# A change to a kernel

A Trainium2 kernel in Tile. Each change is traced through the code before it is run; then its result is given, and at the end why.

## The inputs

From the reference program:

~~~python
kernel_name = 'mk_cond_resid_d4_seqx_r4_9d0153'
~~~

The reference program's inputs, by name, type and shape:

~~~text
x: float32 [32, 64, 1024]
itok_B_78_3631: int32 [32]
itok_B_0_15: int32 [32]
itok_B_1_14: int32 [32]
itok_B_2_6: int32 [32]
L0_cond_log_dt: float32 [64]
L0_cond_C: float32 [64, 64, 2]
L0_cond_log_A_real: float32 [64, 64]
L0_cond_A_imag: float32 [64, 64]
L0_cond_D: float32 [64]
L1_cond_weight: float32 [16, 1024, 1024]
L2_cond_weight: float32 [16, 1024, 1024]
L3_cond_W_gate: float32 [2752, 1024]
L3_cond_W_up: float32 [2752, 1024]
L3_cond_W_down: float32 [1024, 2752]
L3_cond_A_gate: float32 [1, 16, 16, 1024]
L3_cond_B_gate: float32 [1, 16, 2752, 16]
L3_cond_A_up: float32 [1, 16, 16, 1024]
L3_cond_B_up: float32 [1, 16, 2752, 16]
L3_cond_A_down: float32 [1, 16, 16, 2752]
L3_cond_B_down: float32 [1, 16, 1024, 16]
~~~

## The kernel

This version passes the check below. Parts that the changes do not touch are left out, as marked.

~~~python
import math
from contextlib import ExitStack
import concourse.bass as bass
import concourse.tile as tile
from concourse import mybir
from concourse._compat import with_exitstack
F32 = mybir.dt.float32
I32 = mybir.dt.int32
AF = mybir.ActivationFunctionType
ALU = mybir.AluOpType
PE = mybir.EngineType.PE
SP = mybir.EngineType.SP
POOL = mybir.EngineType.Pool
P = 128
B, H, L = 32, 64, 1024
NS = 64
KT = L // P
NCK = 4
BC = B // NCK
TC = BC * H
F = 2752
FM = F // (2 * P)
FH = FM * P
REST = P // 2
BLOCKS = ((0, FM // 2), (FM // 2, FM))
MB = FM // 2
EARLY = 16
FIRST_LOADS = 8
ROTATING = 9
HA = 4
SEG = 3
TH = TC // 2
KH = KT // 2
R = 16
S = 32
NE = 16
NPIECE = 2 * BC
STEPS = 5
AT_GATED, AT_DOWN = 4, 5
GROUPS = (4, 4, 8, 8, 8, 8, 8, 8, 8)
HG = max(GROUPS)
LQ = 32
KROW = P + L
TWO_PI = 2.0 * math.pi
MAGIC = 1.5 * 2.0**23
# ... lines 46 to 50 left out
PI_IN = 3.1415925
CO_LVAL = 0
CO_SEL = CO_LVAL + 2 * LQ
CO_HALF = CO_SEL + LQ
CO_SGN = CO_HALF + 1
CO_POS = CO_SGN + 1
CO_R = CO_POS + KT
CO_OFF = CO_R + 1
CO_BM = CO_OFF + FM + 1
CO_N = CO_BM + 2 * H
@with_exitstack
def kernel_body(
# ... lines 63 to 79 left out
    bgu: bass.AP,
    bd: bass.AP,
    wr: bass.AP,
    wd_rest: bass.AP,
    out: bass.AP,
):
    nc = tc.nc
    cpool = ctx.enter_context(tc.tile_pool(name="cpool", bufs=1))
    xpool = ctx.enter_context(tc.tile_pool(name="xpool", bufs=2))
    wpool = ctx.enter_context(tc.tile_pool(name="wpool", bufs=ROTATING))
    psum = ctx.enter_context(
        tc.tile_pool(name="psum", bufs=8, space=bass.MemoryType.PSUM)
    )
    dpool = ctx.enter_context(
        tc.tile_pool(name="dpool", bufs=1, space=bass.MemoryType.DRAM)
    )
    def ps_tile(name):
        return psum.tile([P, 512], F32, tag="ps", name=name)
    cst = cpool.tile([P, CO_N], F32, tag="cst", name="cst")
    bmask = cst[:, CO_BM : CO_BM + 2 * H]
    def x_tile(c):
        return xpool.tile([P, KT, TC], F32, tag="x", name=f"x{c}")
    ctx.enter_context(tc.manual_schedule(engines={PE}))
# ... lines 103 to 105 left out
    epool = first.enter_context(tc.tile_pool(name="epool", bufs=1, side="right"))
    early = [epool.tile([P, L], F32, tag=f"e{i}", name=f"early{i}") for i in range(EARLY)]
# ... lines 108 to 111 left out
    cd = dpool.tile([NCK - 1, P, H // HA, HA * KT * BC], F32, tag="cd", name="cd")
    ids_sb = cpool.tile([1, 3 * B], I32, tag="ids", name="ids_sb")
    nc.sync.dma_start(ids_sb, ids)
    loads = []
    def layers(c):
        for b in range(c * BC, (c + 1) * BC + 1):
            if b < (c + 1) * BC:
                yield 0, b
            if b > c * BC:
                yield 1, b - 1
    def adapter_id(layer, b, last):
        with ExitStack() as after:
            if len(last) > 3:
                after.enter_context(tc.issue_after(last[-4]))
            return nc.values_load(
                ids_sb[0:1, layer * B + b : layer * B + b + 1],
                engines=[SP],
                min_val=0,
                max_val=NE - 1,
            )
    def load_weight(e, layer, b, kt, own):
        name = f"wa{layer}_{b}_{kt}"
        wt = early.pop(0) if own else wpool.tile([P, L], F32, tag="w", name=name)
        w = (w1, w2)[layer]
        load = nc.sync.dma_start(wt, w[bass.ds(e, 1), kt].rearrange("e p f -> p (e f)"))
        return wt, load.ins
    own = {3 * i + 2 for i in range(len(early))}
    held = {}
    def first_weights():
        rotating = [k for k in range(3 * len(early)) if k not in own][:ROTATING]
        last, at_ = [], None
        for k in sorted([*own, *rotating]):
            layer, b = list(layers(0))[k // KT]
            if at_ != k // KT:
                at_, e = k // KT, adapter_id(layer, b, last)
                last.append(None)
            held[k], last[-1] = load_weight(e, layer, b, k % KT, k in own)
            yield
# ... lines 150 to 164 left out
    before = first_weights()
    def fetch(ha):
        for _ in range(FIRST_LOADS if ha == 0 else 1):
            next(before, None)
    convolution(tc, cst, consts, xt, xf, ssm, lens, xs[0], cd, ps_tile, fetch)
    for _ in before:
        pass
    came = {}
    last_add = []
    def bring(c, quarters):
        if quarters[0] == 0:
            xs.append(x_tile(c))
            with tc.issue_after(done_first[0]):
                nc.sync.dma_start(xs[c], xt[:, c])
        n = H // HA // 4
        for q in quarters:
            t = wpool.tile([P, n * HA, KT * BC], F32, tag="w", name=f"cv{c}_{q}")
            with tc.issue_after(done_first[0]):
                nc.sync.dma_start(
                    t.rearrange("p i k -> p (i k)"),
                    cd[c - 1, :, q * n : (q + 1) * n].rearrange("p g e -> p (g e)"),
                )
            came[q] = t
    def take(c, quarters):
        n = H // 4
        for q in quarters:
            xv = xs[c].rearrange("p k (b h) -> p (k b) h", h=H)[:, :, q * n : (q + 1) * n]
            with tc.issue_after(last_add[-1]):
                nc.vector.tensor_add(xv, xv, came.pop(q).rearrange("p i k -> p k i"))
    il = cpool.tile([P, 3 * NCK], I32, tag="il", name="il")
    nc.sync.dma_start(il, ids_lora)
    rowf = cpool.tile([P, 3 * NCK], F32, tag="rowf", name="rowf")
# ... lines 197 to 199 left out
    rows_half = cpool.tile([P, NCK, 2], I32, tag="rowh", name="rows_half")
    nc.vector.tensor_copy(rows_half.rearrange("p c t -> p (c t)"), rowf[:, NCK:])
    rows = cpool.tile([P, NCK, FM + 1], I32, tag="rows", name="rows")
# ... lines 203 to 210 left out
    ypool = ctx.enter_context(tc.tile_pool(name="ypool", bufs=2, reuse_waits="tile"))
    def adapter(layer, b):
        c, lo = b // BC, (b % BC) * H
# ... lines 214 to 226 left out
        y = ypool.tile([P, 512], F32, tag="y", name=f"y{layer}_{b}")
# ... lines 228 to 230 left out
    def adapters(c):
        for layer, b in layers(c):
            yield adapter(layer, b)
    for _ in adapters(0):
# ... lines 235 to 237 left out
    hpool = ctx.enter_context(tc.tile_pool(name="hpool", bufs=1, reuse_waits="tile"))
    gpool = ctx.enter_context(tc.tile_pool(name="gpool", bufs=2, reuse_waits="tile"))
    def gather(t, table, at_):
        nc.gpsimd.indirect_dma_start(
            out=t,
            out_offset=None,
            in_=table,
            in_offset=bass.IndirectOffsetOnAxis(ap=at_, axis=0),
        )
    def b_rows(c, piece):
        t = gpool.tile([P, 4, P], F32, tag="bgu", name=f"bgu_{c}_{piece}")
        gather(t.rearrange("p g f -> p (g f)"), bgu, rows[:, c, piece : piece + 1])
        return t
    apool = ctx.enter_context(
        tc.tile_pool(name="apool", bufs=MB, side="right", reuse_waits="tile")
    )
    cols = []
    def columns(table, c, n, name):
        raw = gpool.tile([P, BC, n, R], F32, tag="raw", name=f"raw_{name}", bufs=1)
        for b in range(BC):
            with ExitStack() as after:
                if len(cols) > 3:
                    after.enter_context(tc.issue_after(cols[-4]))
                e = nc.values_load(
                    ids_sb[0:1, 2 * B + c * BC + b : 2 * B + c * BC + b + 1],
                    engines=[POOL],
                    min_val=0,
                    max_val=NE - 1,
                )
            load = nc.gpsimd.dma_start(
                raw[:, b], table[bass.ds(e, 1)].rearrange("e p n r -> (e p) n r")
            )
            cols.append(load.ins)
        t = gpool.tile([P, n, BC, R], F32, tag="at", name=f"at_{name}", bufs=1)
        nc.scalar.copy(t, raw.rearrange("p b n r -> p n b r"))
        return t.rearrange("p n b r -> p n (b r)")
    FIRST, SECOND = slice(0, P // 2), slice(P // 2, P)
    tms = {}
    for name in "gu":
        tms[name] = hpool.tile([P, 2 * H], F32, tag=f"tm_{name}", name=f"tm_{name}")
    rest1 = hpool.tile([P, TC], F32, tag="rest1", name="rest1")
    rest2 = hpool.tile([P, 2, TH], F32, tag="rest2", name="rest2")
    def pair(j):
        return slice(2 * R * j, 2 * R * (j + 1))
    def low_rank(at, n, x_of, name):
        ps = ps_tile(f"pl_{name}")[:, : 2 * H]
        for i in range(n):
            x_i = x_of(i)
            for j in range(BC // 2):
                nc.tensor.matmul(
                    ps[pair(j)],
                    at[:, i, pair(j)],
                    x_i[:, 2 * H * j : 2 * H * (j + 1)],
                    start=(i == 0),
                    stop=(i == n - 1),
                )
        return ps
    def low_rank_down(at, acts, name, last):
        v = gpool.tile([P, 2 * H], F32, tag="tv", name=f"tv_{name}", bufs=2)
        ps = low_rank(at, len(acts), lambda i: acts[i], name)
        nc.vector.tensor_mul(v, ps, bmask)
        if last is not None:
            nc.vector.tensor_add(v, v, last)
            for j in range(BC // 2):
                t = rest2[pair(j % 2), j // 2, 2 * H * (j % 2) :][:, : 2 * H]
                nc.vector.tensor_copy(t, v[pair(j)])
        return v
    def expand(bt, name, groups):
        banks = [ps_tile(f"pe{j}_{name}") for j in range(BC // 2)]
        n = max(at_ for _, at_ in groups) + 1
        for g, (table, at_) in enumerate(groups):
            for j, ps in enumerate(banks):
                nc.tensor.matmul(
                    ps[:, at_ * 2 * H : (at_ + 1) * 2 * H],
                    bt[pair(j), g],
                    tms[table][pair(j)],
                    start=(g == 0),
                    stop=True,
                    skip_group_check=True,
                )
        lt = gpool.tile([P, 4, TC], F32, tag="lt", name=f"lt_{name}", bufs=1)
        for j, ps in enumerate(banks):
            nc.scalar.copy(
                lt[:, :n, 2 * H * j : 2 * H * (j + 1)],
                ps[:, : n * 2 * H].rearrange("p (i t) -> p i t", i=n),
            )
        return lt
    def stationary(w, n, name):
        s = gpool.tile([P, 3, KH, P], F32, tag="s", name=f"s_{name}")
        a11, a12, a21, a22 = (w[i][:, k, :n, :] for i in (0, 1) for k in (0, 1))
        s1, s2, s4 = (s[:, i, :n, :] for i in range(3))
        nc.vector.tensor_add(s1, a21, a22)
        nc.vector.tensor_sub(s2, s1, a11)
        nc.vector.tensor_sub(a21, a11, a21)
        nc.vector.tensor_sub(s4, a12, s2)
        return a11, a12, s4, a22, s1, s2, a21
    def moving(b11, b12, b21, b22, t1, t2, t3, t4):
        nc.vector.tensor_sub(t1, b12, b11)
        nc.vector.tensor_sub(t2, b22, t1)
        nc.vector.tensor_sub(t3, b22, b12)
        nc.vector.tensor_sub(t4, b21, t2)
        return b11, b21, b22, t4, t1, t2, t3
    def gated(c, m, xb, between):
        lt = expand(b_rows(c, m), f"{c}_{m}", (("g", 0), ("g", 1), ("u", 2), ("u", 3)))
        lt = lt.rearrange("p (g i) t -> p g i t", g=2)
        cs = []
        for g, w in enumerate((wg, wu)):
            name = f"{c}_{m}_{g}"
            wt = []
            for i in (0, 1):
                t = wpool.tile([P, 2, KH, P], F32, tag="w", name=f"wf{i}_{name}")
                nc.sync.dma_start(t.rearrange("p k s f -> p (k s f)"), w[i, m])
                wt.append(t)
            ws = stationary(wt, KH, name)
            def product(ps, j, start):
                for kt in range(KH):
                    nc.tensor.matmul(
                        ps,
                        ws[j][:, kt, :],
                        xb[j][:, kt, :],
                        start=start and kt == 0,
                        stop=kt == KH - 1,
                        skip_group_check=True,
                    )
            pa, pb, pc = (ps_tile(f"pf{i}_{name}")[:, :TH] for i in range(3))
            cq = gpool.tile([P, 4, TH], F32, tag=f"c{g}", name=f"c_{name}", bufs=1)
            u = gpool.tile([P, TH], F32, tag="u", name=f"u_{name}")
            product(pa, 0, True)
            nc.scalar.copy(u, pa)
            product(pb, 5, True)
            nc.scalar.copy(cq[:, 3], pb)
            nc.vector.tensor_add(u, cq[:, 3], u)
            product(pc, 6, True)
            nc.vector.tensor_add(cq[:, 3], pc, u)
            product(pb, 4, True)
            nc.vector.tensor_add(cq[:, 3], pb, cq[:, 3])
            product(pa, 1, False)
            nc.scalar.copy(cq[:, 0], pa)
            product(pb, 2, False)
            nc.vector.tensor_add(cq[:, 1], pb, u)
            product(pc, 3, False)
            nc.vector.tensor_add(cq[:, 2], pc, u)
            cf = cq.rearrange("p q t -> p (q t)")
            done = nc.vector.tensor_add(cf, cf, lt[:, g].rearrange("p i t -> p (i t)"))
            last_add.append(done.ins)
            cs.append(cq)
            between(2 * m + g)
        act = apool.tile([P, 2, TC], F32, tag="act", name=f"act_{c}_{m}")
        a = act.rearrange("p i (t n) -> p (i t) n", t=2)
        nc.scalar.activation(a, cs[0], AF.Sigmoid)
        nc.vector.tensor_mul(a, a, cs[0])
        nc.vector.tensor_mul(a, a, cs[1])
        return act
    def rest(c):
        bt = b_rows(c, FM)
        for i in range(3):
            wt = wpool.tile([P, KT, P], F32, tag="w", name=f"wr{i}_{c}")
            nc.sync.dma_start(wt.rearrange("p k f -> p (k f)"), wr[i])
            if i == 2:
                lt = expand(bt, f"{c}_rest", (("g", 0), ("u", 1), ("u", 2), ("g", 2)))
                nc.vector.tensor_add(cs[0], pss[0], lt[:, 0])
                nc.vector.tensor_add(cs[1], pss[1], lt[:, 1])
                nc.scalar.activation(rest1, cs[0], AF.Sigmoid)
                nc.vector.tensor_mul(rest1, rest1, cs[0])
                nc.vector.tensor_mul(rest1, rest1, cs[1])
            elif i == 0:
                pss = []
                cr = gpool.tile([P, 3, KH, P], F32, tag="s", name=f"cr_{c}")
                cs = [cr[:, j].rearrange("p k f -> p (k f)") for j in range(3)]
            ps = ps_tile(f"pr{i}_{c}")
            for kt in range(KT):
                nc.tensor.matmul(
                    ps,
                    wt[:, kt, :],
                    xs[c][:, kt, :],
                    start=(kt == 0),
                    stop=(kt == KT - 1),
                )
            pss.append(ps)
        v, up = cs[2], cs[0]
        nc.vector.tensor_add(v, pss[2], lt[:, 2])
        nc.scalar.copy(up[SECOND], v[FIRST])
        a = rest2.rearrange("p i t -> p (i t)")
        nc.gpsimd.memset(a[FIRST], 0.0)
        nc.scalar.activation(a[SECOND], v[SECOND], AF.Sigmoid)
        nc.vector.tensor_mul(a[SECOND], a[SECOND], v[SECOND])
        nc.vector.tensor_mul(a[SECOND], a[SECOND], up[SECOND])
    def prepare(c, name):
        x_c = xs[c]
        at = columns(ag if name == "g" else au, c, KT, f"{name}_{c}")
        ps = low_rank(at, KT, lambda i: x_c[:, i, :], f"{name}_{c}")
        nc.vector.tensor_mul(tms[name], ps, bmask)
        if name == "g":
            return None
        xq = [
            x_c[:, k * KH : (k + 1) * KH, t * TH : (t + 1) * TH]
            for k in (0, 1)
            for t in (0, 1)
        ]
        xd = hpool.tile([P, 7, KH, TH], F32, tag="xd", name=f"xd_{c}")
        for i, q in enumerate((0, 2, 3)):
            nc.scalar.copy(xd[:, 4 + i], xq[q])
        xb = moving(*xq, *(xd[:, i] for i in range(4)))
        return (xd[:, 4], xd[:, 5], xd[:, 6], *xb[3:])
    def ffn(c, xb, others):
# ... lines 443 to 445 left out
        def other(share, of=(2 * FM - STEPS) * AT_GATED + (2 * KH - 3) * AT_DOWN):
            due[0] += share * NPIECE
            while due[1] * of < due[0]:
                next(others, None)
                due[1] += 1
        def between(i):
            if i < STEPS:
                if c + 1 < NCK:
                    if i in (2, 4):
                        take(c + 1, (i - 2, i - 1))
                    if i in (0, 2):
                        bring(c + 1, (i, i + 1))
            else:
                other(AT_GATED)
        rest(c)
        tv = None
        for block, (m0, m1) in enumerate(BLOCKS):
            last = m1 == FM
            n = 2 * MB + (0 if last else 2)
            at = columns(ad[:, block, :, :n], c, n, f"d{block}_{c}")
            acts = []
            for m in range(m0, m1):
                acts.append(gated(c, m, xb, between))
            ins = [act[:, i, :] for i in (0, 1) for act in acts]
            if last:
                wl = gpool.tile([P, 2, 2, L // 2], F32, tag="wl", name=f"wl_{c}", bufs=1)
# ... lines 472 to 477 left out
            else:
                ins += [rest1, rest2.rearrange("p i t -> p (i t)")]
            ab = []
            for i, act in enumerate(acts):
                t3 = apool.tile([P, 4, TH], F32, tag="actd", name=f"actd_{c}_{m0 + i}")
                q = [act[:, h, t * TH : (t + 1) * TH] for h in (0, 1) for t in (0, 1)]
                ab.append(moving(*q, *(t3[:, j] for j in range(4))))
            for h in range(KH):
# ... lines 486 to 493 left out
                for s0 in range(m0, m1, SEG):
                    nt = min(SEG, m1 - s0)
                    end = s0 + nt == m1
                    more = int(end and not last)
                    at_ = s0 + block
                    wt = []
                    for i in (0, 1):
                        t = wpool.tile([P, 2, KH, P], F32, tag="w", name=f"wd{i}_{name}_{s0}")
# ... lines 502 to 510 left out
                    elif end:
                        w = [[wl[:, t, i, h * P : (h + 1) * P] for i in (0, 1)] for t in (0, 1)]
                        tails = {1: (w[0][0], 0), 3: (w[0][1], 0), 4: (w[1][1], 1), 2: (w[1][0], 1)}
                    ws = stationary(wt, nt, f"{name}_{s0}")
                    for j in (0, 5, 6, 4, 1, 3, 2):
                        if end and j in tails:
                            w, t = tails[j]
                            a = rest2[:, t] if last else rest1[:, t * TH : (t + 1) * TH]
                            nc.tensor.matmul(
                                pss[j], w, a, start=False, stop=False, skip_group_check=True
                            )
                        for i in range(nt):
                            m = s0 + i
                            nc.tensor.matmul(
                                pss[j],
                                ws[j][:, i, :],
                                ab[m - m0][j],
                                start=(m == m0 and home[j] % 2 == 0),
                                stop=(m == m1 - 1),
                                skip_group_check=True,
                            )
                    if h == 0 and s0 == m0:
                        tv = low_rank_down(at, ins, f"d{block}_{c}", tv if last else None)
                u = gpool.tile([P, 3, TH], F32, tag="uo", name=f"uo_{name}", bufs=1)
# ... lines 535 to 555 left out
                if not last or h < KH - 3:
# ... lines 557 to 559 left out
    xb = prepare(0, "u")
    for c in range(NCK):
        xb = ffn(c, xb, adapters(c + 1) if c + 1 < NCK else iter(()))
def convolution(tc, cst, consts, xt, xf, ssm, lens, x0, cd, ps_tile, fetch):
    nc = tc.nc
    with ExitStack() as ctx:
        s1 = ctx.enter_context(tc.tile_pool(name="s1", bufs=1))
        s2 = ctx.enter_context(tc.tile_pool(name="s2", bufs=2))
        s3 = ctx.enter_context(tc.tile_pool(name="s3", bufs=3))
        dram = ctx.enter_context(
            tc.tile_pool(name="kdram", bufs=1, space=bass.MemoryType.DRAM)
        )
        par = s1.tile([P, 6, H], F32, tag="par", name="par")
        nc.sync.dma_start(par, ssm)
        nc.sync.dma_start(cst, consts)
        ln = s1.tile([P, B], I32, tag="len", name="ln")
# ... lines 576 to 579 left out
        def small():
            n_small[0] += 1
            return s1.tile([P, H], F32, tag=f"sm{n_small[0]}", name=f"sm{n_small[0]}")
        def col(i):
            return cst[:, i : i + 1]
        def tt(o, a, b, op):
            nc.vector.tensor_tensor(o, a, b, op)
            return o
        def reduced(theta, k):
            nc.vector.tensor_scalar(k, theta, 1.0 / TWO_PI, MAGIC, ALU.mult, ALU.add)
            nc.vector.tensor_scalar(k, k, MAGIC, None, ALU.subtract)
            for part in (C1, C2, C3):
                nc.vector.scalar_tensor_tensor(theta, k, -part, theta, ALU.mult, ALU.add)
            nc.vector.tensor_scalar(theta, theta, PI_IN, -PI_IN, ALU.min, ALU.max)
            return theta
        def cosine(o, r, k):
            nc.scalar.activation(k, r, AF.Abs)
            nc.scalar.activation(o, k, AF.Sin, scale=-1.0, bias=col(CO_HALF))
        def exponential(v):
            n = v.shape[1]
            def new(name, dtype=F32):
                return s1.tile([P, n], dtype, tag=f"ex{name}", name=f"ex{name}")
# ... lines 602 to 618 left out
        def big(g, tag, pool, pairs):
            n = GROUPS[g]
            t = pool.tile([P, (1 + pairs) * HG * LQ], F32, tag=f"b{tag}", name=f"b{tag}{g}")
            if pairs:
                return t[:, : 2 * n * LQ].rearrange("p (i h l) -> p i h l", i=2, h=n)
            return t[:, : n * LQ].rearrange("p (h l) -> p h l", h=n)
        def over_l(g, ap):
            h0, n = sum(GROUPS[:g]), GROUPS[g]
            return ap[:, h0 : h0 + n].unsqueeze(2).to_broadcast([P, n, LQ])
        def powers(g, v, pool, tag):
            o = big(g, tag, pool, True)
            for i in range(2):
                at_ = cst[:, CO_LVAL + i * LQ : CO_LVAL + (i + 1) * LQ]
                at_ = at_.unsqueeze(1).to_broadcast([P, GROUPS[g], LQ])
                nc.gpsimd.tensor_tensor(o[:, i], over_l(g, v), at_, ALU.mult)
            return o
        sized, made = [], []
        def sizes(g):
            rho = powers(g, x, s2, "rho")
            done = nc.scalar.activation(rho, rho, AF.Exp)
            sized.append(done.ins)
            return rho
# ... lines 641 to 689 left out
        kps = dram.tile([H, KROW], F32, tag="kp", name="kp")
        zero = s1.tile([H, P], F32, tag="zero", name="zero")
        nc.gpsimd.memset(zero, 0.0)
        nc.gpsimd.dma_start(kps[:, :P], zero)
        def kernels(g):
# ... lines 695 to 728 left out
            ks = s2.tile([LQ, HG, LQ], F32, tag="ks", name=f"ks{g}")
# ... lines 730 to 735 left out
        def convolve(kp, row, ha, between):
            uf = s3.tile([P, HA, KT, B], F32, tag="uf", name=f"uf{ha}", bufs=2)
            nc.sync.dma_start(uf, xf[:, ha : ha + HA])
            fetch(ha)
            tmp = s2.tile([P, HA, KT * B], F32, tag="tmp", name=f"tmp{ha}")
            for i in range(0, HA, 2):
                hk = s3.tile([P, 2, L], F32, tag="hk", name=f"hk{ha + i}")
# ... lines 743 to 773 left out
            co = s1.tile([P, NCK - 1, HA * KT, BC], F32, tag="co", name=f"co{ha}")
# ... lines 775 to 781 left out
        lnf = s1.tile([P, B], F32, tag="lnf", name="lnf")
        mask = s1.tile([P, KT, B], F32, tag="mask", name="mask")
# ... lines 784 to 792 left out
        for g, n in enumerate(GROUPS):
            h0 = sum(GROUPS[:g])
            def more():
                if len(ready) < min(g + 3, len(GROUPS)):
                    ready.append(kernels(len(ready)))
# ... lines 798 to 813 left out
def _layouts(np, v):
# ... lines 815 to 818 left out
    def states(a):
        return np.concatenate([a.T, a.T])
# ... lines 821 to 830 left out
        axis=1,
    )
    def adapters(w):
        w = w.reshape(NE, KT, 4, S, KT, P)
        return w.transpose(0, 4, 5, 2, 1, 3).reshape(NE, KT, P, L)
    def halves(w, axis):
        w = np.moveaxis(w, axis, 0)
        return w[: 2 * FH].reshape(2, FM, P, -1), w[2 * FH :]
    def hidden(w):
        w, left = halves(w, 0)
        w = w.reshape(2, FM, P, KT, P).transpose(0, 1, 4, 3, 2).reshape(2, FM, P, L)
        left = left.reshape(-1, KT, P).transpose(2, 1, 0)
        return w, left[:, :, :P], left[:, :, P:]
    wg, wg1, wg2 = hidden(v["L3_cond_W_gate"])
    wu, wu1, wu2 = hidden(v["L3_cond_W_up"])
    wr = np.stack([wg1, wu1, np.concatenate([wu2, wg2], axis=2)])
    wd, left = halves(v["L3_cond_W_down"], 1)
    wd = wd.reshape(2, FM, P, 2, KH, P).transpose(3, 4, 2, 0, 1, 5)
    left1 = np.zeros((2, KH, P, 2, 1, P), np.float32)
    left1[:, :, :, 0, 0] = left[:P].reshape(P, 2, KH, P).transpose(1, 2, 0, 3)
    wd = np.concatenate([wd[..., :MB, :], left1, wd[..., MB:, :]], axis=4)
    def a_columns(a):
        return a[0].reshape(NE, R, KT, P).transpose(0, 3, 2, 1)
    ag, au = a_columns(v["L3_cond_A_gate"]), a_columns(v["L3_cond_A_up"])
    a, left = halves(v["L3_cond_A_down"][0].reshape(NE * R, F), 1)
    a = a.reshape(2, 2, MB, P, NE, R).transpose(4, 1, 3, 0, 2, 5)
    ad = np.zeros((NE, 2, P, 2 * MB + 2, R), np.float32)
    ad[:, :, :, : 2 * MB] = a.reshape(NE, 2, P, 2 * MB, R)
    left = left.reshape(P + REST, NE, R).transpose(1, 0, 2)
    ad[:, 0, :, 2 * MB] = left[:, :P]
    ad[:, 0, REST:, 2 * MB + 1] = left[:, P:]
    def b_rows(b):
        b, left = halves(b[0].transpose(1, 0, 2).reshape(F, NE * R), 0)
        return b.transpose(1, 3, 0, 2), left.T
    (bg, bg_left), (bu, bu_left) = b_rows(v["L3_cond_B_gate"]), b_rows(v["L3_cond_B_up"])
    bgu = np.zeros((FM + 1, NE * R, 4, P), np.float32)
    bgu[:FM] = np.concatenate([bg, bu], axis=2)
# ... lines 868 to 875 left out
    arrays = {
# ... lines 877 to 893 left out
        "wr": wr.reshape(3, P, L),
# ... lines 895 to 897 left out
def kernel(**inputs):
# ... lines 899 to 903 left out
    args = [
        nc.dram_tensor(
# ... lines 906 to 909 left out
    out = nc.dram_tensor("out_y", (NCK, KT, P, TC), F32, kind="ExternalOutput").ap()
# ... lines 911 to 919 left out
~~~

## The check

Each version is built for the chip and then run in the instruction-level simulator with its race detector on. The run must end, and the outputs must be finite and agree with the reference within bounds. A version can fail by a data race, a semaphore race, a deadlock, NaN or inf, wrong values, a read of memory that it has not written, or a refusal by the build. The simulator fills memory that was never written with NaN and refuses most reads of bytes that still belong to an earlier tile. Tile gives a tile its slot at its first write; tiles of one tag take their slots in the order in which the code first writes them, while other ready work may be reordered; a deadlock over slots is found when the kernel is built.

## Change 1, to the kernel above

~~~diff
--- before.py
+++ after.py
@@ -22,21 +22,24 @@
 FM = F // (2 * P)
 FH = FM * P
 REST = P // 2
-BLOCKS = ((0, FM // 2), (FM // 2, FM))
-MB = FM // 2
+BLOCKS = ((0, 2), (2, 6), (6, FM))
+MB = 4
+MG = 2
+NG = FM // MG
 EARLY = 16
 FIRST_LOADS = 8
 ROTATING = 9
 HA = 4
-SEG = 3
+SEG = (2, 4, 2)
 TH = TC // 2
 KH = KT // 2
+TQ, KQ = TH // 2, KH // 2
+QP = KQ * P
 R = 16
 S = 32
 NE = 16
 NPIECE = 2 * BC
-STEPS = 5
-AT_GATED, AT_DOWN = 4, 5
+AT_GATED, AT_DOWN = 3, 5
 GROUPS = (4, 4, 8, 8, 8, 8, 8, 8, 8)
 HG = max(GROUPS)
 LQ = 32
@@ -79,6 +82,7 @@
     ad: bass.AP,
     bgu: bass.AP,
     bd: bass.AP,
+    wq: bass.AP,
     wr: bass.AP,
     wd_rest: bass.AP,
     out: bass.AP,
@@ -249,11 +253,18 @@
         gather(t.rearrange("p g f -> p (g f)"), bgu, rows[:, c, piece : piece + 1])
         return t
     apool = ctx.enter_context(
-        tc.tile_pool(name="apool", bufs=MB, side="right", reuse_waits="tile")
+        tc.tile_pool(name="apool", bufs=MB // MG, side="right", reuse_waits="tile")
     )
+    phase = ExitStack()
+    ctx.enter_context(phase)
+    qpool = [phase.enter_context(
+        tc.tile_pool(name="qpool", bufs=1, side="right", reuse_waits="tile")
+    )]
+    sums = [dpool.tile([7, P, 4 * QP], F32, tag=f"sums{i}", name=f"sums{i}") for i in range(2 * NG)]
+    parts = [dpool.tile([4, P, 3 * QP], F32, tag=f"parts{i}", name=f"parts{i}") for i in range(2 * NG)]
     cols = []
-    def columns(table, c, n, name):
-        raw = gpool.tile([P, BC, n, R], F32, tag="raw", name=f"raw_{name}", bufs=1)
+    def columns(table, c, n, name, tag):
+        raw = gpool.tile([P, BC, n, R], F32, tag=tag, name=f"raw_{name}", bufs=1)
         for b in range(BC):
             with ExitStack() as after:
                 if len(cols) > 3:
@@ -292,12 +303,13 @@
                     stop=(i == n - 1),
                 )
         return ps
-    def low_rank_down(at, acts, name, last):
+    def low_rank_down(at, acts, name, tv, last):
         v = gpool.tile([P, 2 * H], F32, tag="tv", name=f"tv_{name}", bufs=2)
         ps = low_rank(at, len(acts), lambda i: acts[i], name)
         nc.vector.tensor_mul(v, ps, bmask)
-        if last is not None:
-            nc.vector.tensor_add(v, v, last)
+        if tv is not None:
+            nc.vector.tensor_add(v, v, tv)
+        if last:
             for j in range(BC // 2):
                 t = rest2[pair(j % 2), j // 2, 2 * H * (j % 2) :][:, : 2 * H]
                 nc.vector.tensor_copy(t, v[pair(j)])
@@ -322,33 +334,73 @@
                 ps[:, : n * 2 * H].rearrange("p (i t) -> p i t", i=n),
             )
         return lt
-    def stationary(w, n, name):
-        s = gpool.tile([P, 3, KH, P], F32, tag="s", name=f"s_{name}")
+    def sides(a11, a12, a21, a22, s1, s2, s3, s4):
+        nc.vector.tensor_add(s1, a21, a22)
+        nc.vector.tensor_sub(s2, s1, a11)
+        nc.vector.tensor_sub(s3, a11, a21)
+        nc.vector.tensor_sub(s4, a12, s2)
+        return a11, a12, s4, a22, s1, s2, s3
+    def stationary(w, n, s):
         a11, a12, a21, a22 = (w[i][:, k, :n, :] for i in (0, 1) for k in (0, 1))
         s1, s2, s4 = (s[:, i, :n, :] for i in range(3))
-        nc.vector.tensor_add(s1, a21, a22)
-        nc.vector.tensor_sub(s2, s1, a11)
-        nc.vector.tensor_sub(a21, a11, a21)
-        nc.vector.tensor_sub(s4, a12, s2)
-        return a11, a12, s4, a22, s1, s2, a21
+        return sides(a11, a12, a21, a22, s1, s2, a21, s4)
+    def s_tile(pool, name):
+        return pool.tile([P, 3, KH, P], F32, tag="s", name=f"s_{name}")
     def moving(b11, b12, b21, b22, t1, t2, t3, t4):
         nc.vector.tensor_sub(t1, b12, b11)
         nc.vector.tensor_sub(t2, b22, t1)
         nc.vector.tensor_sub(t3, b22, b12)
         nc.vector.tensor_sub(t4, b21, t2)
         return b11, b21, b22, t4, t1, t2, t3
-    def gated(c, m, xb, between):
-        lt = expand(b_rows(c, m), f"{c}_{m}", (("g", 0), ("g", 1), ("u", 2), ("u", 3)))
-        lt = lt.rearrange("p (g i) t -> p g i t", g=2)
-        cs = []
-        for g, w in enumerate((wg, wu)):
-            name = f"{c}_{m}_{g}"
+    def low_rank_of(c, gi, g):
+        name = f"{c}_{gi}_{g}"
+        lt = expand(b_rows(c, 2 * gi + g), name, [("gu"[g], i) for i in range(4)])
+        return lt.rearrange("p (i m) t -> p i m t", i=2)
+    def halves(c, gi, g, o, xb, between):
+        name = f"{c}_{gi}_{g}"
+        w = (wg, wu)[g]
+        lt = low_rank_of(c, gi, g)
+        wts, sts, sides_of = [], [], []
+        for m in range(MG):
             wt = []
             for i in (0, 1):
-                t = wpool.tile([P, 2, KH, P], F32, tag="w", name=f"wf{i}_{name}")
-                nc.sync.dma_start(t.rearrange("p k s f -> p (k s f)"), w[i, m])
+                t = wpool.tile([P, 2, KH, P], F32, tag="w", name=f"wf{i}_{name}_{m}")
+                nc.sync.dma_start(t.rearrange("p k s f -> p (k s f)"), w[i, MG * gi + m])
                 wt.append(t)
-            ws = stationary(wt, KH, name)
+            st = s_tile((gpool, qpool[0])[m], f"{name}_{m}")
+            wts.append(wt)
+            sts.append(st)
+            sides_of.append(stationary(wt, KH, st))
+        def kept(q):
+            src = [
+                [wts[m][0] for m in range(MG)],
+                [wts[m][1] for m in range(MG)],
+                [sts[m][:, 0:2] for m in range(MG)],
+                [sts[m][:, 2:3] for m in range(MG)],
+            ][q]
+            n = 1 if q == 3 else 2
+            t = qpool[0].tile([P, 2, 4, KQ, P], F32, tag="kept", name=f"kept{q}_{name}", bufs=2)
+            a11, a12, a21, a22 = (
+                src[m][:, :, k * KQ : (k + 1) * KQ, :] for m in range(MG) for k in range(2)
+            )
+            sides(a11, a12, a21, a22, *(t[:, :n, i] for i in range(4)))
+            nc.gpsimd.dma_start(
+                sums[2 * gi + g][2 * q : 2 * q + n].rearrange("j p e -> p j e"),
+                t[:, :n].rearrange("p j i k f -> p j (i k f)"),
+            )
+        def kept_parts():
+            d = parts[2 * gi + g]
+            for lo, n, at_ in ((0, 1, [wts[m][1][:, 0:1] for m in range(MG)]), (1, 3, sts)):
+                to = d[lo : lo + n].rearrange("j p e -> p j e")
+                nc.gpsimd.dma_start(
+                    to[:, :, : 2 * QP], at_[0][:, :n].rearrange("p j k f -> p j (k f)")
+                )
+                nc.gpsimd.dma_start(
+                    to[:, :, 2 * QP :],
+                    at_[1][:, :n, KQ:].rearrange("p j k f -> p j (k f)"),
+                )
+        for m in range(MG):
+            ws = sides_of[m]
             def product(ps, j, start):
                 for kt in range(KH):
                     nc.tensor.matmul(
@@ -359,37 +411,131 @@
                         stop=kt == KH - 1,
                         skip_group_check=True,
                     )
-            pa, pb, pc = (ps_tile(f"pf{i}_{name}")[:, :TH] for i in range(3))
-            cq = gpool.tile([P, 4, TH], F32, tag=f"c{g}", name=f"c_{name}", bufs=1)
-            u = gpool.tile([P, TH], F32, tag="u", name=f"u_{name}")
+            pa, pb, pc = (ps_tile(f"pf{i}_{name}_{m}")[:, :TH] for i in range(3))
+            c11, c12, c21, c22 = (
+                o[:, i, m, t * TH : (t + 1) * TH] for i in (0, 1) for t in (0, 1)
+            )
+            u = gpool.tile([P, TH], F32, tag="u", name=f"u_{name}_{m}")
             product(pa, 0, True)
             nc.scalar.copy(u, pa)
             product(pb, 5, True)
-            nc.scalar.copy(cq[:, 3], pb)
-            nc.vector.tensor_add(u, cq[:, 3], u)
+            nc.scalar.copy(c22, pb)
+            nc.vector.tensor_add(u, c22, u)
             product(pc, 6, True)
-            nc.vector.tensor_add(cq[:, 3], pc, u)
+            nc.vector.tensor_add(c22, pc, u)
             product(pb, 4, True)
-            nc.vector.tensor_add(cq[:, 3], pb, cq[:, 3])
+            nc.vector.tensor_add(c22, pb, c22)
+            if m == 0:
+                kept_parts()
+            kept(2 * m)
             product(pa, 1, False)
-            nc.scalar.copy(cq[:, 0], pa)
+            nc.scalar.copy(c11, pa)
             product(pb, 2, False)
-            nc.vector.tensor_add(cq[:, 1], pb, u)
+            nc.vector.tensor_add(c12, pb, u)
             product(pc, 3, False)
-            nc.vector.tensor_add(cq[:, 2], pc, u)
-            cf = cq.rearrange("p q t -> p (q t)")
-            done = nc.vector.tensor_add(cf, cf, lt[:, g].rearrange("p i t -> p (i t)"))
-            last_add.append(done.ins)
-            cs.append(cq)
-            between(2 * m + g)
-        act = apool.tile([P, 2, TC], F32, tag="act", name=f"act_{c}_{m}")
-        a = act.rearrange("p i (t n) -> p (i t) n", t=2)
-        nc.scalar.activation(a, cs[0], AF.Sigmoid)
-        nc.vector.tensor_mul(a, a, cs[0])
-        nc.vector.tensor_mul(a, a, cs[1])
+            nc.vector.tensor_add(c21, pc, u)
+            kept(2 * m + 1)
+            o_m = o[:, :, m]
+            done = nc.vector.tensor_add(o_m, o_m, lt[:, :, m])
+            between()
+        last_add.append(done.ins)
+    def quarters(c, gi, g, o, xb, between):
+        name = f"{c}_{gi}_{g}"
+        lt = low_rank_of(c, gi, g)
+        at_sums = {0: 0, 1: 1, 6: 2, 3: 3, 4: 4, 5: 5, 2: 6}
+        at_parts = {6: 0, 4: 1, 5: 2, 2: 3}
+        raw = {0: 0, 1: 1, 3: 2}
+        def load(j):
+            tb = wpool.tile([P, 3, KQ, P], F32, tag="w", name=f"wb{j}_{name}")
+            src = wq[2 * gi + g, raw[j]] if j in raw else parts[2 * gi + g][at_parts[j]]
+            nc.sync.dma_start(tb.rearrange("p i k f -> p (i k f)"), src)
+            ta = wpool.tile([P, 4, KQ, P], F32, tag="w", name=f"wa{j}_{name}")
+            nc.sync.dma_start(
+                ta.rearrange("p i k f -> p (i k f)"), sums[2 * gi + g][at_sums[j]]
+            )
+            a11, a12, a22 = (tb[:, i] for i in range(3))
+            s1, s2, s3, s4 = (ta[:, i] for i in range(4))
+            return a11, a12, s4, a22, s1, s2, s3
+        def unit(js):
+            n = len(js)
+            ws = [load(j) for j in js]
+            def product(ps, i, start):
+                for w, j, to in zip(ws, js, range(n)):
+                    for k in range(KQ):
+                        nc.tensor.matmul(
+                            ps[:, to * TQ : (to + 1) * TQ],
+                            w[i][:, k, :],
+                            xb[:, j, SLOT[i], k, :],
+                            start=start and k == 0 and to == 0,
+                            stop=k == KQ - 1,
+                            skip_group_check=True,
+                        )
+            js_ = "".join(map(str, js))
+            banks = [ps_tile(f"pq{i}_{name}_{js_}")[:, : n * TQ] for i in range(5 - n)]
+            pa, pb, pc, pd = (banks + banks[1:2])[:4]
+            t = gpool.tile([P, 4, 2 * TQ], F32, tag="t", name=f"t_{name}_{js_}", bufs=1)
+            c11, c12, c21, c22 = (t[:, i, : n * TQ] for i in range(4))
+            u = gpool.tile([P, 2 * TQ], F32, tag="u", name=f"u_{name}_{js_}")[:, : n * TQ]
+            product(pa, 0, True)
+            nc.scalar.copy(u, pa)
+            product(pb, 5, True)
+            nc.scalar.copy(c22, pb)
+            nc.vector.tensor_add(u, c22, u)
+            product(pc, 6, True)
+            nc.vector.tensor_add(c22, pc, u)
+            product(pd, 4, True)
+            nc.vector.tensor_add(c22, pd, c22)
+            product(pa, 1, False)
+            nc.scalar.copy(c11, pa)
+            for i in (3, 2) if n == 1 else (2, 3):
+                ps, to = ((pd, c12), (pc, c21))[i - 2]
+                product(ps, i, False)
+                nc.vector.tensor_add(to, ps, u)
+            return [
+                t[:, :, i * TQ : (i + 1) * TQ].rearrange("p (m q) n -> p m q n", m=2)
+                for i in range(n)
+            ]
+        def quarter(t):
+            return [
+                t[:, i, :, q * TH : (q + 1) * TH].rearrange("p m (q n) -> p m q n", q=2)
+                for i in (0, 1)
+                for q in (0, 1)
+            ]
+        add = nc.vector.tensor_add
+        c11, c12, c21, c22 = quarter(o)
+        l11, l12, _, _ = quarter(lt)
+        p1, p6 = unit((0, 5))
+        add(c12, p1, p6)
+        add(c11, p1, l11)
+        p2, p7 = unit((1, 6))
+        add(c21, c12, p7)
+        add(c11, c11, p2)
+        between()
+        p5, p3 = unit((4, 2))
+        add(c22, c21, p5)
+        add(c12, c12, p5)
+        add(c12, c12, p3)
+        (p4,) = unit((3,))
+        add(c12, c12, l12)
+        add(c21, c21, p4)
+        done = add(o[:, 1], o[:, 1], lt[:, 1])
+        last_add.append(done.ins)
+        between()
+    def gated(c, gi, xb, between):
+        f = quarters if c else halves
+        act = apool.tile([P, 2, MG, TC], F32, tag="act", name=f"act_{c}_{gi}")
+        f(c, gi, 0, act, xb, lambda: between(2 * gi))
+        sg = gpool.tile([P, 2, MG, TC], F32, tag="cu", name=f"sg_{c}_{gi}", bufs=1)
+        for i in (0, 1):
+            nc.scalar.activation(sg[:, i], act[:, i], AF.Sigmoid)
+            nc.vector.tensor_mul(act[:, i], act[:, i], sg[:, i])
+        up = gpool.tile([P, 2, MG, TC], F32, tag="cu", name=f"up_{c}_{gi}", bufs=1)
+        f(c, gi, 1, up, xb, lambda: between(2 * gi + 1))
+        for i in (0, 1):
+            nc.vector.tensor_mul(act[:, i], act[:, i], up[:, i])
         return act
     def rest(c):
-        bt = b_rows(c, FM)
+        bt = b_rows(c, 2 * NG)
         for i in range(3):
             wt = wpool.tile([P, KT, P], F32, tag="w", name=f"wr{i}_{c}")
             nc.sync.dma_start(wt.rearrange("p k f -> p (k f)"), wr[i])
@@ -402,7 +548,7 @@
                 nc.vector.tensor_mul(rest1, rest1, cs[1])
             elif i == 0:
                 pss = []
-                cr = gpool.tile([P, 3, KH, P], F32, tag="s", name=f"cr_{c}")
+                cr = s_tile(gpool, f"cr_{c}")
                 cs = [cr[:, j].rearrange("p k f -> p (k f)") for j in range(3)]
             ps = ps_tile(f"pr{i}_{c}")
             for kt in range(KT):
@@ -422,9 +568,10 @@
         nc.scalar.activation(a[SECOND], v[SECOND], AF.Sigmoid)
         nc.vector.tensor_mul(a[SECOND], a[SECOND], v[SECOND])
         nc.vector.tensor_mul(a[SECOND], a[SECOND], up[SECOND])
+    SLOT = (0, 2, 3, 6, 4, 5, 1)
     def prepare(c, name):
         x_c = xs[c]
-        at = columns(ag if name == "g" else au, c, KT, f"{name}_{c}")
+        at = columns(ag if name == "g" else au, c, KT, f"{name}_{c}", "cu")
         ps = low_rank(at, KT, lambda i: x_c[:, i, :], f"{name}_{c}")
         nc.vector.tensor_mul(tms[name], ps, bmask)
         if name == "g":
@@ -434,54 +581,78 @@
             for k in (0, 1)
             for t in (0, 1)
         ]
-        xd = hpool.tile([P, 7, KH, TH], F32, tag="xd", name=f"xd_{c}")
-        for i, q in enumerate((0, 2, 3)):
-            nc.scalar.copy(xd[:, 4 + i], xq[q])
-        xb = moving(*xq, *(xd[:, i] for i in range(4)))
-        return (xd[:, 4], xd[:, 5], xd[:, 6], *xb[3:])
+        if c == 0:
+            xd = qpool[0].tile([P, 7, KH, TH], F32, tag="xd", name=f"xd_{c}")
+            for i, q in enumerate((0, 2, 3)):
+                nc.scalar.copy(xd[:, 4 + i], xq[q])
+            xb = moving(*xq, *(xd[:, i] for i in range(4)))
+            return (xd[:, 4], xd[:, 5], xd[:, 6], *xb[3:])
+        xd = qpool[0].tile([P, 7, 7, KQ, TQ], F32, tag="xd", name=f"xd_{c}")
+        def q_of(k, t):
+            q = xq[2 * k + t].rearrange("p (k s) (t n) -> p k t s n", k=2, t=2)
+            return [q[:, i] for i in (0, 1)]
+        def at_(j):
+            return [xd[:, j, 2 * i : 2 * i + 2] for i in (0, 1)]
+        for i in (0, 1):
+            b11, b12, b21, b22 = (q_of(k, t)[i] for k in (0, 1) for t in (0, 1))
+            moving(b11, b12, b21, b22, *(at_(j)[i] for j in (4, 5, 6, 3)))
+            for j, q in zip(range(3), (b11, b21, b22)):
+                nc.scalar.copy(at_(j)[i], q)
+        b11, b12, b21, b22, t1, t2, t4 = (xd[:, :, i] for i in range(7))
+        moving(b11, b12, b21, b22, t1, t2, b12, t4)
+        return xd
     def ffn(c, xb, others):
         x_c = xs[c]
         ready = None
         due = [0, 0]
-        def other(share, of=(2 * FM - STEPS) * AT_GATED + (2 * KH - 3) * AT_DOWN):
+        def other(share, of=4 * (NG - 1) * AT_GATED + (KH + 1) * AT_DOWN):
             due[0] += share * NPIECE
             while due[1] * of < due[0]:
                 next(others, None)
                 due[1] += 1
+        came_at = [0]
         def between(i):
-            if i < STEPS:
-                if c + 1 < NCK:
-                    if i in (2, 4):
-                        take(c + 1, (i - 2, i - 1))
-                    if i in (0, 2):
-                        bring(c + 1, (i, i + 1))
-            else:
+            if i >= 2:
                 other(AT_GATED)
+            elif c + 1 < NCK:
+                came_at[0] += 1
+                if came_at[0] == 1:
+                    bring(c + 1, (0, 1))
+                if came_at[0] == 3:
+                    take(c + 1, (0, 1))
+                    bring(c + 1, (2, 3))
         rest(c)
         tv = None
         for block, (m0, m1) in enumerate(BLOCKS):
             last = m1 == FM
-            n = 2 * MB + (0 if last else 2)
-            at = columns(ad[:, block, :, :n], c, n, f"d{block}_{c}")
+            n = 2 * (m1 - m0) + (0 if block else 2)
             acts = []
-            for m in range(m0, m1):
-                acts.append(gated(c, m, xb, between))
-            ins = [act[:, i, :] for i in (0, 1) for act in acts]
+            for gi in range(m0 // MG, m1 // MG):
+                acts.append(gated(c, gi, xb, between))
+            at = columns(ad[:, block, :, :n], c, n, f"d{block}_{c}", "t")
+            if c == 0 and last:
+                phase.close()
+                qpool[0] = ctx.enter_context(
+                    tc.tile_pool(name="qpool1", bufs=1, side="right", reuse_waits="tile")
+                )
+            tiles = [act[:, :, m] for act in acts for m in range(MG)]
+            ins = [act[:, i, :] for i in (0, 1) for act in tiles]
             if last:
-                wl = gpool.tile([P, 2, 2, L // 2], F32, tag="wl", name=f"wl_{c}", bufs=1)
+                wl = gpool.tile([P, 2, 2, L // 2], F32, tag="lt", name=f"wl_{c}", bufs=1)
                 for t in (0, 1):
                     wl_t = wl[:, t].rearrange("p i f -> p (i f)")
                     gather(wl_t[FIRST], bd, rows_half[FIRST, c, t : t + 1])
                     with tc.issue_after(done_first[0]):
                         nc.sync.dma_start(wl_t[SECOND], wd_rest)
                 nc.vector.tensor_sub(wl[:, 1, 0], wl[:, 1, 0], wl[:, 1, 1])
-            else:
+            elif block == 0:
                 ins += [rest1, rest2.rearrange("p i t -> p (i t)")]
             ab = []
-            for i, act in enumerate(acts):
-                t3 = apool.tile([P, 4, TH], F32, tag="actd", name=f"actd_{c}_{m0 + i}")
+            for i, act in enumerate(tiles):
+                if i % MG == 0:
+                    t3 = apool.tile([P, MG, 4, TH], F32, tag="actd", name=f"actd_{c}_{m0 + i}")
                 q = [act[:, h, t * TH : (t + 1) * TH] for h in (0, 1) for t in (0, 1)]
-                ab.append(moving(*q, *(t3[:, j] for j in range(4))))
+                ab.append(moving(*q, *(t3[:, i % MG, j] for j in range(4))))
             for h in range(KH):
                 name = f"{c}_{block}_{h}"
                 if last and h >= KH - 2 and c + 1 < NCK:
@@ -491,11 +662,11 @@
                 banks = [ps_tile(f"po{j}_{name}") for j in range(4)]
                 home = {0: 0, 5: 1, 6: 2, 4: 3, 1: 4, 3: 5, 2: 6}
                 pss = [banks[home[j] // 2][:, home[j] % 2 * TH :][:, :TH] for j in range(7)]
-                for s0 in range(m0, m1, SEG):
-                    nt = min(SEG, m1 - s0)
+                for s0 in range(m0, m1, SEG[block]):
+                    nt = min(SEG[block], m1 - s0)
                     end = s0 + nt == m1
-                    more = int(end and not last)
-                    at_ = s0 + block
+                    more = int(end and block == 0)
+                    at_ = s0 + (block > 0)
                     wt = []
                     for i in (0, 1):
                         t = wpool.tile([P, 2, KH, P], F32, tag="w", name=f"wd{i}_{name}_{s0}")
@@ -508,12 +679,12 @@
                         less = wt[0][:, 1, nt]
                         nc.vector.tensor_sub(less, *w)
                         tails = {1: (w[0], 0), 3: (w[1], 0), 4: (w[1], 1), 2: (less, 1)}
-                    elif end:
+                    elif end and last:
                         w = [[wl[:, t, i, h * P : (h + 1) * P] for i in (0, 1)] for t in (0, 1)]
                         tails = {1: (w[0][0], 0), 3: (w[0][1], 0), 4: (w[1][1], 1), 2: (w[1][0], 1)}
-                    ws = stationary(wt, nt, f"{name}_{s0}")
+                    ws = stationary(wt, nt, s_tile(gpool, f"{name}_{s0}"))
                     for j in (0, 5, 6, 4, 1, 3, 2):
-                        if end and j in tails:
+                        if end and (more or last) and j in tails:
                             w, t = tails[j]
                             a = rest2[:, t] if last else rest1[:, t * TH : (t + 1) * TH]
                             nc.tensor.matmul(
@@ -530,8 +701,8 @@
                                 skip_group_check=True,
                             )
                     if h == 0 and s0 == m0:
-                        tv = low_rank_down(at, ins, f"d{block}_{c}", tv if last else None)
-                u = gpool.tile([P, 3, TH], F32, tag="uo", name=f"uo_{name}", bufs=1)
+                        tv = low_rank_down(at, ins, f"d{block}_{c}", tv, last)
+                u = gpool.tile([P, 3, TH], F32, tag="t", name=f"uo_{name}", bufs=1)
                 p1, p2, p3, p4, p5, p6, p7 = pss
                 x11, x12, x21, x22 = (
                     x_c[:, h + i * KH, t * TH : (t + 1) * TH] for i in (0, 1) for t in (0, 1)
@@ -553,7 +724,9 @@
                     for i in (0, 1):
                         ht = h + i * KH
                         nc.scalar.dma_start(out[c, ht], x_c[:, ht, :])
-                if not last or h < KH - 3:
+                if block == 0 and h == 1 and c + 1 < NCK:
+                    take(c + 1, (2, 3))
+                if block == 1 or (last and h < KH - 3):
                     other(AT_DOWN)
         return ready
     prepare(0, "g")
@@ -844,27 +1017,36 @@
     wg, wg1, wg2 = hidden(v["L3_cond_W_gate"])
     wu, wu1, wu2 = hidden(v["L3_cond_W_up"])
     wr = np.stack([wg1, wu1, np.concatenate([wu2, wg2], axis=2)])
+    def quarters(w):
+        w = w.reshape(2, NG, MG, P, 2, 2, QP)
+        w = np.stack([w[0, :, :, :, 0], w[0, :, :, :, 1], w[1, :, :, :, 1]], axis=1)
+        return np.concatenate([w[:, :, 0, :, 0], w[:, :, 0, :, 1], w[:, :, 1, :, 1]], axis=3)
+    wq = np.stack([quarters(wg), quarters(wu)], axis=1).reshape(2 * NG, 3, P, 3 * QP)
     wd, left = halves(v["L3_cond_W_down"], 1)
     wd = wd.reshape(2, FM, P, 2, KH, P).transpose(3, 4, 2, 0, 1, 5)
     left1 = np.zeros((2, KH, P, 2, 1, P), np.float32)
     left1[:, :, :, 0, 0] = left[:P].reshape(P, 2, KH, P).transpose(1, 2, 0, 3)
-    wd = np.concatenate([wd[..., :MB, :], left1, wd[..., MB:, :]], axis=4)
+    wd = np.concatenate([wd[..., : BLOCKS[0][1], :], left1, wd[..., BLOCKS[0][1] :, :]], axis=4)
     def a_columns(a):
         return a[0].reshape(NE, R, KT, P).transpose(0, 3, 2, 1)
     ag, au = a_columns(v["L3_cond_A_gate"]), a_columns(v["L3_cond_A_up"])
     a, left = halves(v["L3_cond_A_down"][0].reshape(NE * R, F), 1)
-    a = a.reshape(2, 2, MB, P, NE, R).transpose(4, 1, 3, 0, 2, 5)
-    ad = np.zeros((NE, 2, P, 2 * MB + 2, R), np.float32)
-    ad[:, :, :, : 2 * MB] = a.reshape(NE, 2, P, 2 * MB, R)
+    a = a.reshape(2, FM, P, NE, R).transpose(3, 2, 0, 1, 4)
+    ad = np.zeros((NE, len(BLOCKS), P, 2 * MB, R), np.float32)
+    for i, (m0, m1) in enumerate(BLOCKS):
+        n = 2 * (m1 - m0)
+        ad[:, i, :, :n] = a[:, :, :, m0:m1].reshape(NE, P, n, R)
     left = left.reshape(P + REST, NE, R).transpose(1, 0, 2)
-    ad[:, 0, :, 2 * MB] = left[:, :P]
-    ad[:, 0, REST:, 2 * MB + 1] = left[:, P:]
+    n = 2 * BLOCKS[0][1]
+    ad[:, 0, :, n] = left[:, :P]
+    ad[:, 0, REST:, n + 1] = left[:, P:]
     def b_rows(b):
         b, left = halves(b[0].transpose(1, 0, 2).reshape(F, NE * R), 0)
-        return b.transpose(1, 3, 0, 2), left.T
+        b = b.reshape(2, NG, MG, P, NE * R).transpose(1, 4, 0, 2, 3)
+        return b.reshape(NG, NE * R, 2 * MG, P), left.T
     (bg, bg_left), (bu, bu_left) = b_rows(v["L3_cond_B_gate"]), b_rows(v["L3_cond_B_up"])
     bgu = np.zeros((FM + 1, NE * R, 4, P), np.float32)
-    bgu[:FM] = np.concatenate([bg, bu], axis=2)
+    bgu[:FM] = np.stack([bg, bu], axis=1).reshape(FM, NE * R, 4, P)
     bgu[FM, :, 0], bgu[FM, :, 1] = bg_left[:, :P], bu_left[:, :P]
     bgu[FM, :, 2, :REST], bgu[FM, :, 3, REST:] = bu_left[:, P:], bg_left[:, P:]
     bd = v["L3_cond_B_down"][0].transpose(0, 2, 1).reshape(NE * R, L)
@@ -891,6 +1073,7 @@
         "ad": ad,
         "bgu": bgu.reshape((FM + 1) * NE * R, 4 * P),
         "bd": bd,
+        "wq": wq,
         "wr": wr.reshape(3, P, L),
         "wd_rest": v["L3_cond_W_down"][:, F - REST :].T,
     }
~~~

### Trace

1. Hunks in order.
 - Constants: three `BLOCKS`, MB=4, MG=2, NG=5, `SEG = (2, 4, 2)`, TQ=128, KQ=2, QP=256.
 - New input `wq`. `apool` bufs become 2, new `qpool`, and DRAM tiles `sums` and `parts`.
 - `columns` takes a tag ("cu" or "t"). `low_rank_down` splits `tv` from `last`.
 - `sides`, `stationary` and `s_tile` are factored. `gated` becomes `halves` (c=0) or `quarters` (c>0), with tags "kept", "t", "cu" and new PSUM tiles.
 - `prepare` builds `xd` in `qpool[0]`, in a 7x7 form for c>0.
 - `ffn`: pacing, pool swap, "lt" for `wl`, "t" for `uo`, per-block segments, and the tail condition `end and (more or last)`.
 - `_layouts`: `wq`, `wd`, `ad` and `bgu` reordered.

2. Numbers: F=2752, FM=10, TC=512, TH=256, KT=8, KH=4. Blocks are m 0..1, 2..5 and 6..9. `gi` runs 0, then 1..2, then 3..4.

3. Space. `apool` goes from 40 KiB (5x4 plus 5x4) to 32 KiB. `hpool` loses `xd`, 28 KiB. `qpool` at c=0 is 28 (xd) + 16 (kept x2) + 6 (s) = 50 KiB, and `qpool1` is 49x256x4 B = 49 KiB. `gpool` loses raw 6, at 2, c0 and c1 8, wl 8 and uo 3, and gains t 4 and cu 8, so -15 KiB. Net is about -1 KiB.

4. `kept` and `kept_parts`. Is `sums` in the order that `quarters` reads? q=0 stores wt[0], that is a11 and a12, to rows 0 and 1. q=1 stores wt[1], where a21 already holds s3, to rows 2 and 3. q=2 stores s1 and s2 to rows 4 and 5, and q=3 stores s4 to row 6. `at_sums = {0: 0, 1: 1, 6: 2, 3: 3, 4: 4, 5: 5, 2: 6}` agrees. `parts` row 0 is s3 and rows 1..3 are s1, s2, s4, as `at_parts` says; columns 0..511 come from m=0 and 512..767 from `KQ:` of m=1, giving a11, a12, a22. All ten pairs (gi, g) are written at c=0, before c=1 reads them as tracked DRAM tiles.

5. `wq`: `raw = {0: 0, 1: 1, 3: 2}` needs a11, a12, a22. The host stacks w[0,..,0], w[0,..,1], w[1,..,1] and concatenates three QP pieces into 768 columns. `tb` is [P, 3, 2, 128], also 768.

6. `halves` at c=0. pa takes product 0, then product 1 without start; pb takes 5, is read, restarts with 4, then takes 2; pc takes 6 then 3. One group per bank, as before. Output c11..c22 are slices of `o`, and `lt[:, :, m]` matches the host's (i, m) order in `bgu`. `done` is bound by the loop before `last_add.append`.

7. `quarters`. With n=2 there are 3 banks and `pd` is `pb`; `product(pd, 4, True)` follows the reads of `pb`. With n=1 there are 4 banks, and the order (3, 2) maps 3 to pc and 2 to pd. `start and k == 0 and to == 0` clears the bank once, and the `to=1` columns then overwrite on clear bits, the first idiom in the Trainium skill's PSUM page. The recombination gives c12 = P1+P6+P5+P3, c21 = P1+P6+P7+P4, c22 = P1+P6+P7+P5. `SLOT` is assigned before the first call.

8. Slots. "cu" is raw, then sg, then up, each consumed before the next writer. "t" is a unit's result, consumed before the next unit, then raw, then uo. "lt" holds `wl` to the end of the last block, and the next `lt` comes in `rest(c+1)`. `phase.close()` follows the last `halves` of c=0, which is the last user of that `xd` and "kept"; `qpool1` is first written in `prepare(1, ...)`. No cycle appears.

9. Pacing. `between` is called twice per (gi, g), so `came_at` reaches 4 in gi=0; bring at 1, take and bring at 3, and the last take at block 0, h=1. Adapters start at i>=2, which is gi=1 in block 1, after that take. At the first take `last_add` already holds g=0's instruction.

10. `ad`: (NE, P, 2, m1-m0, R) flattened is i-major, as `ins = [act[:, i, :] for i in (0, 1) for act in tiles]`. Block 0 has n=6, with the rest rows at 4 and 5. `tv` is chained through three blocks, and only the last copies into `rest2`.

11. Down loop, segment by segment. Block 2: s0=6 (first), s0=8 (end). Block 1: s0=2, nt=4, first and end, but more=0 and last is false, so no tails. Block 0: `range(0, 2, 2)` gives only s0=0, nt=2, so `end` is true, `more = int(end and block == 0)` is 1, and m0=0 lies in the same segment. In the old code block 0 had s0=0 and s0=3, with the tails at s0=3 only.

12. Question: what happens when the tail and the group's opening matmul share a segment? For each j the tail comes first: `pss[j], w, a, start=False, stop=False`. Then i=0 issues with `start=(m == m0 and home[j] % 2 == 0)`. Homes are 0:0, 5:1, 6:2, 4:3, 1:4, 3:5, 2:6; tails are on j = 1, 3, 4, 2.
 - j=4, home 3: bank 1 was cleared by j=6 and its columns are clear, so the tail overwrites and the m terms add. Correct.
 - j=1, home 4: the tail writes bank 2, then m=0 issues with start=True on the same columns. As the Trainium skill's PSUM page states, a `first_mm` matmul clears the bits of the bank and overwrites. The tail is gone.
 - j=3, home 5: its tail follows j=1's start, so it survives.
 - j=2, home 6: same as j=1; the tail in bank 3 is overwritten by m=0.

13. Are those two tails needed? j=1 carries `(w[0], 0)` times `rest1[:, 0:256]`, the only contribution of the leftover down weights to product P2. j=2 carries `less` times `rest1[:, 256:512]` in P3, which cancels what the j=3 and j=4 tails put into the outputs sharing P3. Losing them drops the 128 leftover hidden features' term from one quadrant and leaves an uncancelled or missing term in another, for each h and each c. Lines 502 to 510 are partly left out, but they only load the segment's weights and prepare the tail operands; the order of the two matmuls is printed and untouched.

14. Could the stray tail fail earlier? It may add to a previous occupant's values where bits are still set, as the first access to its bank by a new PSUM tile. The result is overwritten by the start, so no NaN survives; whether the simulator counts this accumulation as a read of another tile's bytes is not shown. TensorE writes in issue order, so no race follows from it.

15. Weighing. Steps 3 to 10 close on the printed lines. Step 12 is certain on every schedule: block 0's single segment starts P2 and P3 after their tails. The values stay finite, so the forecast is an output mismatch; a refusal of the first tail as a stale read is the lesser possibility.

Verdict before the run: it gives wrong values (chance of passing: 5 in 100).

### Result

The version read memory that it had not written, or went out of bounds.

~~~text
RuntimeError: Attempt to read data for psum tensor po2_0_0_0_3689 (id: 89) accessed memory that's potentially conflicting with
  - pf0_0_0_1_0_3469 (line 101, id: 81)
~~~

## Trying a fix

Step 12 found this fault, and step 14 weighed the refusal. `po2_0_0_0` is bank 2 for c=0, block 0, h=0: the tail of j=1, home 4, accumulates there before any start, while the bytes still belong to `pf0_0_0_1_0`, a `halves` product tile.

~~~diff
--- before.py
+++ after.py
@@ -685,12 +685,12 @@
                     ws = stationary(wt, nt, s_tile(gpool, f"{name}_{s0}"))
                     for j in (0, 5, 6, 4, 1, 3, 2):
-                        if end and (more or last) and j in tails:
-                            w, t = tails[j]
-                            a = rest2[:, t] if last else rest1[:, t * TH : (t + 1) * TH]
-                            nc.tensor.matmul(
-                                pss[j], w, a, start=False, stop=False, skip_group_check=True
-                            )
                         for i in range(nt):
                             m = s0 + i
+                            if i == nt - 1 and end and (more or last) and j in tails:
+                                w, t = tails[j]
+                                a = rest2[:, t] if last else rest1[:, t * TH : (t + 1) * TH]
+                                nc.tensor.matmul(
+                                    pss[j], w, a, start=False, stop=False, skip_group_check=True
+                                )
                             nc.tensor.matmul(
                                 pss[j],
~~~

Every segment that has tails has nt=2, so each tail now comes after the i=0 term and before the i=1 term. In block 0 the start of j=1 or j=2 has then claimed and cleared its bank, and the tail adds to it. In block 2 only the order of the sums changes. No tile or count changes. The remaining risk is a second fault in the slots or the quarter path, which this early refusal could have hidden. Chance of passing: 77 in 100.

The patched version passed the check.

The pass bears out that the fault lay in the tails placed before their bank's start, and shows no second fault; the patched version was not run on a chip. The patch cures the fault and gives up no part of the change. Block 2 was already in order, and no run tested its moved tails alone. With `i == nt - 1`, a block whose one segment has nt=1 would again put the tail first.

## Why change 1 failed

A matmul with `start=False` adds where the bit is set, as the PSUM page has it, so it depends on what the bank holds; the check's text refuses such use of an earlier tile's bytes. Before the change, the tails of block 0 stood in segment s0=3, after segment s0=0 had opened every bank.

A chip would be harmed (not run): by the PSUM page a `first_mm` matmul overwrites its output, so the tails of j=1 and j=2 vanish and values are wrong.

The trace in hindsight. Step 12 found the fault; steps 14 and 15 misjudged how it shows. Step 14 says "whether the simulator counts this accumulation as a read of another tile's bytes is not shown", and step 15 ranks the mismatch first. But the check's text refuses a read of bytes that still belong to an earlier tile, and accumulating reads what it adds to. `product(pa, 0, True)` sets the bits on columns 0 to 255, exactly the columns of home 4. The refusal comes before any output exists to compare.

Counting the `ps` slots would have shown the reuse: three `pf` tiles for m=0, three for m=1, then `po0` and `po1` make eight, and `po2` is the ninth.

Step 13 is also loose: the j=2 term cancels only against j=4. j=3 is P4, which shares no output with P3, so the c12 output would likely be left with `w[1]` times `rest1[:, 256:512]` where `w[0]` belongs.

To carry over. When segments of an accumulation loop are resized so that the first is also the last, check that any extra `start=False` matmul still follows the group's `start` in its bank; if it comes first, it accumulates, where the bits are set, onto the bank's earlier tile, a refused read here, before the start erases it.
